# Reordering the final chunk's epilogue on ScalarE and VectorE: MLP layers of the first half against the previous chunk's layer norm

A Trainium2 kernel in raw Bass, reviewed for correctness before it was run.

## The reference

~~~python
import numpy as np
import jax
import jax.numpy as jnp
def _softmax(x, axis=-1):
    return jax.nn.softmax(x, axis=axis)
def _gelu(x):
    return jax.nn.gelu(x, approximate=True)
def _silu(x):
    return jax.nn.silu(x)
def _sigmoid(x):
    return jax.nn.sigmoid(x)
def _layernorm(x, axis=-1, eps=1e-05):
    m = jnp.mean(x, axis=axis, keepdims=True)
    v = jnp.var(x, axis=axis, keepdims=True)
    return (x - m) / jnp.sqrt(v + eps)
def _scatter_add(tgt, idx, src, axis=0):
    return tgt.at[idx].add(src)
def _segment_sum(src, seg, n):
    return jax.ops.segment_sum(src, seg, n)
kernel_name = 'mk_adj_resnorm_d1_adj_r2_ec4b5b'
def setup_inputs(seed: int=0):
    np.random.seed(seed)
    _w = jnp.asarray
    def _rec_inputs():
        import jax
        import jax.numpy as jnp
        _gk = jax.random.key(seed)
        x = -0.0005207 + 1.001 * jax.random.normal(jax.random.fold_in(_gk, 1), (4096, 128), jnp.float32)
        _a = jax.random.bernoulli(jax.random.fold_in(_gk, 2), 0.00195312, (4096, 4096))
        _a = jnp.logical_or(_a, jnp.swapaxes(_a, -1, -2))
        _a = jnp.logical_or(_a, jnp.eye(4096, dtype=bool))
        _af = _a.astype(jnp.float32)
        _af = _af * jax.random.uniform(jax.random.fold_in(_gk, 3), (4096, 4096), jnp.float32, 0.05, 1)
        adj = _af
        return (x, adj)
    x, adj = _rec_inputs()
    def _L0_gnn_setup():
        import jax, jax.numpy as jnp
        import numpy as np
        N = 4096
        D = 128
        L = 3
        def _cxin_conv(x, a, eps, W, b):
            ax = a @ x
            h = ax + (1.0 + eps[0]) * ax
            for i in range(L):
                h = jax.nn.relu(h @ W[i].T + b[i])
            return h
        key = jax.random.key(seed)
        ks = jax.random.split(key, 8)
        s = 1.0 / np.sqrt(D)
        return {'x1': jax.random.normal(ks[0], (N, D), jnp.float32), 'x2': jax.random.normal(ks[1], (N, D), jnp.float32), 'G1': jax.random.uniform(ks[2], (N, N), jnp.float32), 'G2': jax.random.uniform(ks[3], (N, N), jnp.float32), 'eps1': jnp.zeros((1,), jnp.float32), 'eps2': jnp.zeros((1,), jnp.float32), 'W1': jax.random.normal(ks[4], (L, D, D), jnp.float32) * s, 'b1': jnp.zeros((L, D), jnp.float32), 'W2': jax.random.normal(ks[5], (L, D, D), jnp.float32) * s, 'b2': jnp.zeros((L, D), jnp.float32), 'Wm': jax.random.normal(ks[6], (D, 2 * D), jnp.float32) * (1.0 / np.sqrt(2 * D)), 'bm': jnp.zeros((D,), jnp.float32)}
    _L0_gnn_all = _L0_gnn_setup()
    _L0_gnn_in = {k: v for k, v in _L0_gnn_all.items() if k in ('x2', 'eps1', 'eps2', 'W1', 'b1', 'W2', 'b2', 'Wm', 'bm')}
    del _L0_gnn_all
    return {'x': x, 'adj': adj, 'L0_gnn_x2': _L0_gnn_in['x2'], 'L0_gnn_eps1': _L0_gnn_in['eps1'], 'L0_gnn_eps2': _L0_gnn_in['eps2'], 'L0_gnn_W1': _L0_gnn_in['W1'], 'L0_gnn_b1': _L0_gnn_in['b1'], 'L0_gnn_W2': _L0_gnn_in['W2'], 'L0_gnn_b2': _L0_gnn_in['b2'], 'L0_gnn_Wm': _L0_gnn_in['Wm'], 'L0_gnn_bm': _L0_gnn_in['bm']}
def reference(x, adj, L0_gnn_x2, L0_gnn_eps1, L0_gnn_eps2, L0_gnn_W1, L0_gnn_b1, L0_gnn_W2, L0_gnn_b2, L0_gnn_Wm, L0_gnn_bm):
    import jax
    import jax.numpy as jnp
    def _L0_gnn_ref(x1, x2, G1, G2, eps1, eps2, W1, b1, W2, b2, Wm, bm):
        import jax, jax.numpy as jnp
        import numpy as np
        N = 4096
        D = 128
        L = 3
        def _cxin_conv(x, a, eps, W, b):
            ax = a @ x
            h = ax + (1.0 + eps[0]) * ax
            for i in range(L):
                h = jax.nn.relu(h @ W[i].T + b[i])
            return h
        out1 = _cxin_conv(x1, G1, eps1, W1, b1)
        out2 = _cxin_conv(x2, G2, eps2, W2, b2)
        merged = jnp.concatenate((out1, out2), axis=1)
        return merged @ Wm.T + bm
    x = _layernorm(x + _L0_gnn_ref(x, L0_gnn_x2, adj, adj, L0_gnn_eps1, L0_gnn_eps2, L0_gnn_W1, L0_gnn_b1, L0_gnn_W2, L0_gnn_b2, L0_gnn_Wm, L0_gnn_bm), axis=-1)
    return x
_drawn_inputs = setup_inputs
def setup_inputs(seed=0):
    import zlib
    import numpy as np
    out = dict(_drawn_inputs(seed))
    spreads = {'L0_gnn_b1': (0.0, 0.1), 'L0_gnn_b2': (0.0, 0.1), 'L0_gnn_bm': (0.0, 0.1)}
    factors = {}
    for name, (base, spread) in spreads.items():
        noise = np.random.default_rng([zlib.crc32(name.encode()), seed]).standard_normal(out[name].shape)
        drawn = base * np.exp(spread * noise) if base else spread * noise
        out[name] = jnp.asarray(drawn.astype(out[name].dtype))
    for name, factor in factors.items():
        out[name] = (out[name] * factor).astype(out[name].dtype)
    return out
~~~

## The kernel before

This version passed the check below.

~~~python
import concourse.bass as bass
from concourse import mybir
from contextlib import ExitStack
P = 128
def graph_layer_kernel(nc, xs, adj, eps, w1, b1, w2, b2, wm, bm, out):
    F32, F32R, BF16 = mybir.dt.float32, mybir.dt.float32r, mybir.dt.bfloat16
    ALU, ACT = mybir.AluOpType, mybir.ActivationFunctionType
    CHUNKS, GROUPS, _, _ = adj.shape
    _, N, D = xs.shape
    TILES = N // P
    GK = TILES // GROUPS
    CT = TILES // CHUNKS
    CW = CT * P
    HT = CT // 2
    HW = HT * P
    LAYERS = w1.shape[1]
    RAW, SPLIT = 4, 8
    LAST = CHUNKS - 1
    EPS = 1e-5
    WARM = 9
    out_tiles = out.rearrange("(p t) d -> p t d", p=P)
    out_chunks = out.rearrange("(p c t) d -> c p t d", p=P, t=CT)
    x_tiles = xs.rearrange("b (p t) d -> p b t d", p=P)
    ctx = ExitStack()
    with ctx:
        def sb(name, shape, dt=F32):
            return ctx.enter_context(nc.sbuf_tensor(name, shape, dt))
        def pb(name, shape):
            return ctx.enter_context(nc.psum_tensor(name, shape, F32))
        def sem(name):
            return ctx.enter_context(nc.semaphore(name))
        a_raw = sb("a_raw", [P, RAW, GK * CW])
        a_hi = sb("a_hi", [P, SPLIT, GK * CW], F32R)
        a_lo = sb("a_lo", [P, SPLIT, GK * CW], F32R)
        x_raw = sb("x_raw", [P, 2, TILES, D])
        x_hi = sb("x_hi", [P, 2, TILES, D], F32R)
        x_lo = sb("x_lo", [P, 2, TILES, D], F32R)
        w_raw = sb("w_raw", [P, 2 * LAYERS + 2, D])
        w_hi = sb("w_hi", [P, 2 * LAYERS, D], F32R)
        w_lo = sb("w_lo", [P, 2 * LAYERS, D], F32R)
        wm_parts = sb("wm_parts", [P, 2, 2, D], F32R)
        bias = sb("bias", [P, 2, LAYERS])
        eps_in = sb("eps_in", [P, 2])
        two_eps = sb("two_eps", [P, 2])
        bm_all = sb("bm_all", [P, D])
        var_eps = sb("var_eps", [P, 1])
        table_warm = sb("table_warm", [P, 1])
        pe_warm = sb("pe_warm", [P, CW], BF16)
        h = sb("h", [P, 2, CW])
        h_hi = sb("h_hi", [P, 2, CW], F32R)
        h_lo = sb("h_lo", [P, 2, CW], F32R)
        y = sb("y", [P, CT, D])
        y_out = sb("y_out", [P, CT, D])
        stats = sb("stats", [P, CT, 6])
        mean_var = sb("mean_var", [P, CT, 2])
        std = sb("std", [P, CT])
        rstd = sb("rstd", [P, CT])
        ps_ax = [pb(f"ps_ax{b}", [P, CW]) for b in range(2)]
        ps_z = [pb(f"ps_z{b}", [P, CW]) for b in range(2)]
        ps_m = pb("ps_m", [P, CT, 2, D])
        ps_ax_end = [pb(f"ps_ax_end{b}", [P, CW]) for b in range(2)]
        ps_m_end = ps_ax[0]
        x_landed = [sem(f"x_landed{g}") for g in range(GROUPS)]
        tile_landed = [sem(f"tile_landed{s}") for s in range(RAW * GK)]
        raw_landed = [sem(f"raw_landed{s}") for s in range(RAW)]
        w_landed = sem("w_landed")
        small_landed = sem("small_landed")
        bm_landed = sem("bm_landed")
        stored = sem("stored")
        last_stored = sem("last_stored")
        x_hi_ready = sem("x_hi_ready")
        x_lo_ready = sem("x_lo_ready")
        x_res_ready = sem("x_res_ready")
        w_hi_ready = sem("w_hi_ready")
        w_lo_ready = sem("w_lo_ready")
        const_ready = sem("const_ready")
        two_eps_ready = sem("two_eps_ready")
        pe_warm_ready = sem("pe_warm_ready")
        hi_ready = sem("hi_ready")
        lo_ready = sem("lo_ready")
        group_used = sem("group_used")
        ax_done = sem("ax_done")
        z_done = sem("z_done")
        h_ready = sem("h_ready")
        h_hi_ready = sem("h_hi_ready")
        h_lo_ready = sem("h_lo_ready")
        m_done = sem("m_done")
        y_hi_done = sem("y_hi_done")
        y_ready = sem("y_ready")
        stats_done = sem("stats_done")
        var_done = sem("var_done")
        std_done = sem("std_done")
        rstd_done = sem("rstd_done")
        y_out_ready = sem("y_out_ready")
        end_ax_ready = sem("end_ax_ready")
        end_h_ready = [sem(f"end_h_ready{u}") for u in range(HT)]
        end_z_done = [sem(f"end_z_done{u}") for u in range(HT)]
        def end_cols(u):
            return slice(HW + u * P, HW + (u + 1) * P)
        def split_count(c, g):
            return c * GROUPS + (TILES - GROUPS + g + 1)
        block = ctx.enter_context(nc.Block())
        @block.sync
        def _(sp):
            for g in range(GROUPS):
                tiles = slice(g * GK, (g + 1) * GK)
                sp.dma_start(x_raw[:, :, tiles, :], x_tiles[:, :, tiles, :]).then_inc(x_landed[g], 16)
                if g >= RAW:
                    sp.wait_ge(lo_ready, (g - RAW + 1) * GK)
                for k in range(GK):
                    sp.dma_start(a_raw[:, g % RAW, k * CW:(k + 1) * CW],
                                 adj[0, g, :, k * CW:(k + 1) * CW]).then_inc(tile_landed[g % RAW * GK + k], 16)
            with sp.Fori(1, LAST) as c:
                for g in range(GROUPS):
                    sp.wait_ge(lo_ready, split_count(c, g - RAW))
                    sp.dma_start(a_raw[:, g % RAW], adj[bass.ds(c, 1), g].rearrange("o p n -> p (o n)")).then_inc(raw_landed[g % RAW], 16)
            for g in range(GROUPS):
                sp.wait_ge(lo_ready, split_count(LAST, g - RAW))
                sp.dma_start(a_raw[:, g % RAW], adj[LAST, g]).then_inc(raw_landed[g % RAW], 16)
            for half in range(2):
                sp.wait_ge(y_out_ready, LAST + half + 1)
                tiles = slice(half * HT, (half + 1) * HT)
                sp.dma_start(out_chunks[LAST, :, tiles, :], y_out[:, tiles, :]).then_inc(last_stored, 16)
            sp.wait_ge(stored, 16 * LAST)
            sp.wait_ge(last_stored, 32)
        @block.gpsimd
        def _(pool):
            pool.wait_ge(x_hi_ready, 2)
            pool.dma_start(w_raw[:, 0:LAYERS], w1).then_inc(w_landed, 16)
            pool.dma_start(w_raw[:, LAYERS:2 * LAYERS], w2).then_inc(w_landed, 16)
            pool.dma_start(w_raw[:, 2 * LAYERS:], wm).then_inc(w_landed, 16)
            pool.dma_start(bias[:, 0], b1).then_inc(small_landed, 16)
            pool.dma_start(bias[:, 1], b2).then_inc(small_landed, 16)
            pool.dma_start(eps_in[:], eps[None, :].broadcast_to([P, 2])).then_inc(small_landed, 16)
            pool.dma_start(bm_all[:], bm[None, :].broadcast_to([P, D])).then_inc(bm_landed, 16)
            pool.wait_ge(bm_landed, 16)
            for c in range(CHUNKS):
                pool.wait_ge(x_lo_ready, (c + 1) * CT // GK)
                rows = x_raw[:, 0, c * CT:(c + 1) * CT, :]
                nc.gpsimd.tensor_tensor(rows, rows, bm_all[:, None, :].broadcast_to([P, CT, D]),
                                        ALU.add).then_inc(x_res_ready, 1)
            with pool.Fori(0, LAST) as c:
                pool.wait_ge(y_out_ready, c + 1)
                pool.dma_start(out_chunks[bass.ds(c, 1)].rearrange("o p t d -> p (o t d)"),
                               y_out[:].rearrange("p t d -> p (t d)")).then_inc(stored, 16)
        @block.scalar
        def _(act):
            def split_hi(c, g):
                act.wait_ge(raw_landed[g % RAW], (c * (GROUPS // RAW) + (g // RAW + 1 - GROUPS // RAW)) * 16)
                act.wait_ge(group_used, c * GROUPS + (g - SPLIT + 1))
                nc.scalar.activation(a_hi[:, g % SPLIT], a_raw[:, g % RAW], ACT.Copy).then_inc(hi_ready, 1)
            def ax_hi(s, last_group, w):
                for b in range(2):
                    if b == 0:
                        act.wait_ge(ax_done, s + 1)
                    else:
                        act.wait_ge(group_used, last_group)
                    nc.scalar.activation(h_hi[:, b, 0:w], ps_ax[b][:, 0:w], ACT.Copy,
                                         scale=two_eps[:, b:b + 1]).then_inc(h_hi_ready, 1)
            def relu(s, l, w):
                for b in range(2):
                    act.wait_ge(z_done, s * (2 * LAYERS) + (2 * l + b + 1))
                    nc.scalar.activation(h[:, b, 0:w], ps_z[b][:, 0:w], ACT.Relu,
                                         bias=bias[:, b, l:l + 1]).then_inc(h_ready, 1)
            def std_dev(s, tiles):
                act.wait_ge(var_done, s + 1)
                nc.scalar.activation(std[:, tiles], mean_var[:, tiles, 1], ACT.Sqrt,
                                     bias=var_eps[:]).then_inc(std_done, 1)
            act.wait_ge(const_ready, 1)
            nc.scalar.activation(table_warm[:], var_eps[:], ACT.Sqrt)
            for g in range(GROUPS):
                tiles = slice(g * GK, (g + 1) * GK)
                act.wait_ge(x_landed[g], 16)
                nc.scalar.activation(x_hi[:, :, tiles, :], x_raw[:, :, tiles, :], ACT.Copy).then_inc(x_hi_ready, 1)
                for k in range(GK):
                    act.wait_ge(tile_landed[g % RAW * GK + k], (g // RAW + 1) * 16)
                    if g >= SPLIT and k == 0:
                        act.wait_ge(group_used, g - SPLIT + 1)
                    cols = slice(k * CW, (k + 1) * CW)
                    nc.scalar.activation(a_hi[:, g % SPLIT, cols], a_raw[:, g % RAW, cols],
                                         ACT.Copy).then_inc(hi_ready, 1)
                if g == GROUPS - 2:
                    act.wait_ge(w_landed, 48)
                    nc.scalar.activation(w_hi[:], w_raw[:, 0:2 * LAYERS], ACT.Copy)
                    nc.scalar.activation(wm_parts[:, :, 0, :], w_raw[:, 2 * LAYERS:], ACT.Copy).then_inc(w_hi_ready, 1)
                    act.wait_ge(small_landed, 48)
                    act.wait_ge(two_eps_ready, 1)
            with act.Fori(1, LAST) as c:
                split_hi(c, 0)
                split_hi(c, 1)
                ax_hi(c - 1, c * GROUPS, CW)
                for l in range(LAYERS):
                    split_hi(c, 2 * l + 2)
                    split_hi(c, 2 * l + 3)
                    relu(c - 1, l, CW)
                for g in range(2 * LAYERS + 2, 2 * LAYERS + 7):
                    split_hi(c, g)
                std_dev(c - 1, slice(0, CT))
                for g in range(2 * LAYERS + 7, GROUPS):
                    split_hi(c, g)
            split_hi(LAST, 0)
            split_hi(LAST, 1)
            ax_hi(LAST - 1, LAST * GROUPS, CW)
            for l in range(LAYERS):
                for g in range(4 * l + 2, 4 * l + 6) if l else (2, 3):
                    split_hi(LAST, g - 2 * bool(l))
                relu(LAST - 1, l, CW)
            for g in range(4 * LAYERS, GROUPS - 2):
                split_hi(LAST, g)
            act.wait_ge(m_done, LAST)
            ax_hi(LAST, LAST * GROUPS + GROUPS // 2, HW)
            split_hi(LAST, GROUPS - 2)
            split_hi(LAST, GROUPS - 1)
            relu(LAST, 0, HW)
            std_dev(LAST - 1, slice(0, CT))
            for l in range(1, LAYERS):
                relu(LAST, l, HW)
            for b in range(2):
                if b == 0:
                    std_dev(LAST, slice(0, HT))
                for l in range(LAYERS):
                    act.wait_ge(end_z_done[0], b * LAYERS + l + 1)
                    nc.scalar.activation(h[:, b, end_cols(0)], ps_z[0][:, 0:P], ACT.Relu,
                                         bias=bias[:, b, l:l + 1]).then_inc(end_h_ready[0], 1)
            std_dev(LAST + 1, slice(HT, CT))
        @block.vector
        def _(dve):
            def split_lo(c, g):
                dve.wait_ge(hi_ready, split_count(c, g))
                nc.vector.tensor_tensor(a_lo[:, g % SPLIT], a_raw[:, g % RAW], a_hi[:, g % SPLIT].bitcast(F32),
                                        ALU.subtract).then_inc(lo_ready, 1)
            def ax_lo(s, w):
                for b in range(2):
                    dve.wait_ge(h_hi_ready, s * (2 * LAYERS + 2) + (b + 1))
                    nc.vector.scalar_tensor_tensor(out=h_lo[:, b, 0:w], in0=ps_ax[b][:, 0:w],
                                                   scalar=two_eps[:, b:b + 1], in1=h_hi[:, b, 0:w].bitcast(F32),
                                                   op0=ALU.mult, op1=ALU.subtract).then_inc(h_lo_ready, 1)
            def split_h(s, l, w):
                for b in range(2):
                    n = 2 * l + b + 1
                    dve.wait_ge(h_ready, s * (2 * LAYERS) + n)
                    nc.vector.tensor_copy(h_hi[:, b, 0:w], h[:, b, 0:w]).then_inc(h_hi_ready, 1)
                    dve.wait_ge(h_hi_ready, s * (2 * LAYERS + 2) + (2 + n))
                    nc.vector.tensor_tensor(h_lo[:, b, 0:w], h[:, b, 0:w], h_hi[:, b, 0:w].bitcast(F32),
                                            ALU.subtract).then_inc(h_lo_ready, 1)
            def norm_sum(s, rows, tiles):
                dve.wait_ge(m_done, s + 1)
                nc.vector.tensor_tensor(y[:, tiles, :], ps_m[:, tiles, 0, :], rows, ALU.add).then_inc(y_hi_done, 1)
                dve.wait_ge(y_hi_done, s + 1)
                nc.vector.tensor_tensor(y[:, tiles, :], ps_m[:, tiles, 1, :], y[:, tiles, :], ALU.add).then_inc(y_ready, 1)
            def norm_stats(s, tiles):
                dve.wait_ge(y_ready, s + 1)
                for t in range(tiles.start, tiles.stop):
                    last = nc.vector.bn_stats(stats[:, t, :], y[:, t, :])
                last.then_inc(stats_done, 1)
            def norm_var(tiles):
                for t in range(tiles.start, tiles.stop):
                    last = nc.vector.bn_aggr(mean_var[:, t, :], stats[:, t, :])
                last.then_inc(var_done, 1)
            def norm_apply(s, tiles):
                dve.wait_ge(std_done, s + 1)
                nc.vector.reciprocal(rstd[:, tiles], std[:, tiles]).then_inc(rstd_done, 1)
                dve.wait_ge(rstd_done, s + 1)
                for t in range(tiles.start, tiles.stop):
                    last = nc.vector.tensor_scalar(y_out[:, t, :], y[:, t, :], mean_var[:, t, 0:1], rstd[:, t:t + 1],
                                                   ALU.subtract, ALU.mult)
                last.then_inc(y_out_ready, 1)
            ALL, HALF, OTHER_HALF = slice(0, CT), slice(0, HT), slice(HT, CT)
            nc.vector.memset(pe_warm[:], 0.0).then_inc(pe_warm_ready, 1)
            nc.vector.memset(var_eps[:], EPS).then_inc(const_ready, 1)
            for g in range(GROUPS):
                tiles = slice(g * GK, (g + 1) * GK)
                dve.wait_ge(x_hi_ready, g + 1)
                nc.vector.tensor_tensor(x_lo[:, :, tiles, :], x_raw[:, :, tiles, :], x_hi[:, :, tiles, :].bitcast(F32),
                                        ALU.subtract).then_inc(x_lo_ready, 1)
                for k in range(GK):
                    dve.wait_ge(hi_ready, g * GK + k + 1)
                    cols = slice(k * CW, (k + 1) * CW)
                    nc.vector.tensor_tensor(a_lo[:, g % SPLIT, cols], a_raw[:, g % RAW, cols],
                                            a_hi[:, g % SPLIT, cols].bitcast(F32), ALU.subtract).then_inc(lo_ready, 1)
                if g == GROUPS - 2:
                    dve.wait_ge(w_hi_ready, 1)
                    nc.vector.tensor_tensor(w_lo[:], w_raw[:, 0:2 * LAYERS], w_hi[:].bitcast(F32), ALU.subtract)
                    nc.vector.tensor_tensor(wm_parts[:, :, 1, :], w_raw[:, 2 * LAYERS:],
                                            wm_parts[:, :, 0, :].bitcast(F32), ALU.subtract).then_inc(w_lo_ready, 1)
                if g == GROUPS - 3:
                    dve.wait_ge(small_landed, 48)
                    nc.vector.tensor_scalar(two_eps[:], eps_in[:], 1.0, 1.0, ALU.add, ALU.add).then_inc(two_eps_ready, 1)
            dve.wait_ge(two_eps_ready, 1)
            dve.wait_ge(x_res_ready, CHUNKS)
            with dve.Fori(1, LAST) as c:
                split_lo(c, 0)
                split_lo(c, 1)
                ax_lo(c - 1, CW)
                for l in range(LAYERS):
                    split_lo(c, 2 * l + 2)
                    split_lo(c, 2 * l + 3)
                    split_h(c - 1, l, CW)
                for g in range(2 * LAYERS + 2, 2 * LAYERS + 5):
                    split_lo(c, g)
                norm_sum(c - 1, x_raw[:, 0, bass.ds((c - 1) * CT, CT), :], ALL)
                norm_stats(c - 1, ALL)
                dve.wait_ge(stats_done, c)
                split_lo(c, 2 * LAYERS + 5)
                norm_var(ALL)
                split_lo(c, 2 * LAYERS + 6)
                norm_apply(c - 1, ALL)
                for g in range(2 * LAYERS + 7, GROUPS - 1):
                    split_lo(c, g)
                dve.wait_ge(stored, c * 16)
                split_lo(c, GROUPS - 1)
            split_lo(LAST, 0)
            split_lo(LAST, 1)
            ax_lo(LAST - 1, CW)
            for l in range(LAYERS):
                for g in range(4 * l + 2, 4 * l + 6) if l else (2, 3):
                    split_lo(LAST, g - 2 * bool(l))
                split_h(LAST - 1, l, CW)
            for g in range(4 * LAYERS, GROUPS - 2):
                split_lo(LAST, g)
            ax_lo(LAST, HW)
            split_lo(LAST, GROUPS - 2)
            split_lo(LAST, GROUPS - 1)
            split_h(LAST, 0, HW)
            norm_sum(LAST - 1, x_raw[:, 0, (LAST - 1) * CT:LAST * CT, :], ALL)
            norm_stats(LAST - 1, ALL)
            dve.wait_ge(stats_done, LAST)
            norm_var(ALL)
            split_h(LAST, 1, HW)
            norm_apply(LAST - 1, ALL)
            split_h(LAST, 2, HW)
            for b in range(2):
                dve.wait_ge(ax_done, LAST + 2 + b)
                nc.vector.tensor_scalar(h[:, b, HW:], ps_ax_end[b][:, 0:HW], two_eps[:, b:b + 1], None,
                                        ALU.mult).then_inc(end_ax_ready, 1)
                for l in range(LAYERS):
                    if b == 0 and l == 0:
                        norm_sum(LAST, x_raw[:, 0, LAST * CT:LAST * CT + HT, :], HALF)
                        norm_stats(LAST, HALF)
                        dve.wait_ge(stats_done, LAST + 1)
                        norm_var(HALF)
                    if b == 0 and l == 1:
                        dve.wait_ge(stored, LAST * 16)
                        norm_apply(LAST, HALF)
                    dve.wait_ge(end_z_done[1], b * LAYERS + l + 1)
                    nc.vector.tensor_scalar(h[:, b, end_cols(1)], ps_z[1][:, 0:P], bias[:, b, l:l + 1], 0.0,
                                            ALU.add, ALU.max).then_inc(end_h_ready[1], 1)
            dve.wait_ge(m_done, LAST + 2)
            nc.vector.tensor_tensor(y[:, OTHER_HALF, :], ps_m_end[:, 0:HW].rearrange("p (t d) -> p t d", d=D),
                                    x_raw[:, 0, LAST * CT + HT:, :], ALU.add).then_inc(y_ready, 1)
            norm_stats(LAST + 1, OTHER_HALF)
            dve.wait_ge(stats_done, LAST + 2)
            norm_var(OTHER_HALF)
            norm_apply(LAST + 1, OTHER_HALF)
        @block.tensor
        def _(pe):
            def matmul3(dst, w_parts, m_parts, start, stop):
                (wh, wl), (mh, ml) = w_parts, m_parts
                nc.tensor.matmul(dst, wh, mh, start=start, stop=False)
                nc.tensor.matmul(dst, wl, mh, start=False, stop=False)
                return nc.tensor.matmul(dst, wh, ml, start=False, stop=stop)
            def adj_branch(ps, b, g, t0, tiles, w):
                for k in range(tiles):
                    t = t0 + k
                    cols = slice(k * w, (k + 1) * w)
                    last = matmul3(ps[b][:, 0:w], (x_hi[:, b, t, :], x_lo[:, b, t, :]),
                                   (a_hi[:, g % SPLIT, cols], a_lo[:, g % SPLIT, cols]), t == 0, t == TILES - 1)
                return last
            def adj_pair(c, l):
                halves = isinstance(c, int) and c == LAST
                tiles, w = (2 * GK, HW) if halves else (GK, CW)
                groups = GROUPS // 2 if halves else GROUPS
                for b in range(2):
                    if l == 0:
                        pe.wait_ge(h_lo_ready, (c - 1) * (2 * LAYERS + 2) + (b + 1))
                    for g in (2 * l, 2 * l + 1):
                        if b == 0:
                            pe.wait_ge(lo_ready, split_count(c, g))
                        last = adj_branch(ps_ax, b, g, g * tiles, tiles, w)
                        if b == 1:
                            last.then_inc(group_used, 1)
                        elif g == groups - 1:
                            last.then_inc(ax_done, 1)
            def layer(s, l, w):
                for b in range(2):
                    pe.wait_ge(h_lo_ready, s * (2 * LAYERS + 2) + (2 * l + b + 1))
                    i = b * LAYERS + l
                    matmul3(ps_z[b][:, 0:w], (w_hi[:, i, :], w_lo[:, i, :]), (h_hi[:, b, 0:w], h_lo[:, b, 0:w]),
                            True, True).then_inc(z_done, 1)
            def merge(s, tiles):
                pe.wait_ge(h_lo_ready, s * (2 * LAYERS + 2) + (2 * LAYERS + 2))
                for t in range(tiles):
                    cols = slice(t * P, (t + 1) * P)
                    dst = ps_m[:, t].rearrange("p a d -> p (a d)")
                    for b in range(2):
                        wm_b = wm_parts[:, b].rearrange("p a d -> p (a d)")
                        nc.tensor.matmul(dst, h_hi[:, b, cols], wm_b, start=b == 0, stop=False)
                        last = nc.tensor.matmul(dst, h_lo[:, b, cols], wm_b, start=False, stop=b == 1)
                last.then_inc(m_done, 1)
            PAIRS = GROUPS // 2
            pe.wait_ge(pe_warm_ready, 1)
            for _ in range(WARM):
                nc.tensor.matmul(ps_z[0][:], pe_warm[:, 0:P], pe_warm[:], start=True, stop=True)
            for t in range(TILES - 2 * GK):
                g, k = divmod(t, GK)
                cols = slice(k * CW, (k + 1) * CW)
                hi, lo = a_hi[:, g % SPLIT, cols], a_lo[:, g % SPLIT, cols]
                if k == 0:
                    pe.wait_ge(x_lo_ready, g + 1)
                pe.wait_ge(hi_ready, t + 1)
                for b in range(2):
                    nc.tensor.matmul(ps_ax[b][:], x_hi[:, b, t, :], hi, start=t == 0, stop=False)
                    nc.tensor.matmul(ps_ax[b][:], x_lo[:, b, t, :], hi, start=False, stop=False)
                pe.wait_ge(lo_ready, t + 1)
                for b in range(2):
                    last = nc.tensor.matmul(ps_ax[b][:], x_hi[:, b, t, :], lo, start=False, stop=False)
                if k == GK - 1:
                    last.then_inc(group_used, 1)
            pe.wait_ge(x_lo_ready, GROUPS)
            pe.wait_ge(lo_ready, TILES)
            for b in range(2):
                for g in (GROUPS - 2, GROUPS - 1):
                    last = adj_branch(ps_ax, b, g, g * GK, GK, CW)
                    if b == 1:
                        last.then_inc(group_used, 1)
                if b == 0:
                    last.then_inc(ax_done, 1)
            pe.wait_ge(w_lo_ready, 1)
            with pe.Fori(1, LAST) as c:
                adj_pair(c, 0)
                for l in range(LAYERS):
                    layer(c - 1, l, CW)
                    adj_pair(c, l + 1)
                merge(c - 1, CT)
                for l in range(LAYERS + 1, PAIRS):
                    adj_pair(c, l)
            for l in range(LAYERS):
                adj_pair(LAST, l)
                layer(LAST - 1, l, CW)
            adj_pair(LAST, LAYERS)
            merge(LAST - 1, CT)
            def end_layer(b, l):
                for u in range(HT):
                    if l == 0:
                        pe.wait_ge(end_ax_ready, b + 1)
                    else:
                        pe.wait_ge(end_h_ready[u], b * LAYERS + l)
                    nc.tensor.matmul(ps_z[u][:, 0:P], w_raw[:, b * LAYERS + l, :], h[:, b, end_cols(u)],
                                     start=True, stop=True).then_inc(end_z_done[u], 1)
            def end_merge(b):
                for u in range(HT):
                    pe.wait_ge(end_h_ready[u], (b + 1) * LAYERS)
                    last = nc.tensor.matmul(ps_m_end[:, u * D:(u + 1) * D], h[:, b, end_cols(u)],
                                            w_raw[:, 2 * LAYERS + b, :], start=b == 0 and u == 0,
                                            stop=b == 1 and u == HT - 1)
                return last
            half_pairs = [(g, g + 1) for g in range(GROUPS // 2, GROUPS, 2)]
            for l, pair in enumerate(half_pairs):
                for g in pair:
                    pe.wait_ge(lo_ready, split_count(LAST, g))
                    last = adj_branch(ps_ax_end, 0, g, (g - GROUPS // 2) * 2 * GK, 2 * GK, HW)
                if l < LAYERS:
                    layer(LAST, l, HW)
                else:
                    last.then_inc(ax_done, 1)
                    merge(LAST, HT)
            for l, pair in enumerate(half_pairs):
                for g in pair:
                    last = adj_branch(ps_ax_end, 1, g, (g - GROUPS // 2) * 2 * GK, 2 * GK, HW)
                if l < LAYERS:
                    end_layer(0, l)
                else:
                    last.then_inc(ax_done, 1)
            end_merge(0)
            for l in range(LAYERS):
                end_layer(1, l)
            end_merge(1).then_inc(m_done, 1)
def kernel(x, adj, L0_gnn_x2, L0_gnn_eps1, L0_gnn_eps2, L0_gnn_W1, L0_gnn_b1, L0_gnn_W2, L0_gnn_b2, L0_gnn_Wm,
           L0_gnn_bm):
    import numpy as np
    import concourse.bacc as bacc
    from concourse.bass_utils import run_bass_kernel_spmd
    n, d = x.shape
    tiles, chunk_tiles, groups = n // P, 4, 16
    chunks, group_tiles, half_tiles = tiles // chunk_tiles, tiles // groups, chunk_tiles // 2
    by_tile = np.asarray(adj).reshape(P, chunks, chunk_tiles, P, tiles).transpose(1, 4, 3, 2, 0)
    blocks = np.empty((chunks, groups, P, group_tiles * chunk_tiles * P), adj.dtype)
    blocks[:-1] = (by_tile[:-1].reshape(chunks - 1, groups, group_tiles, P, chunk_tiles, P)
                   .transpose(0, 1, 3, 2, 4, 5).reshape(blocks[:-1].shape))
    blocks[-1] = (by_tile[-1].reshape(groups // 2, 2 * group_tiles, P, 2, half_tiles, P)
                  .transpose(3, 0, 2, 1, 4, 5).reshape(blocks[-1].shape))
    layers = lambda w: np.asarray(w).transpose(2, 0, 1)
    arrays = {
        "xs": np.stack([np.asarray(x), np.asarray(L0_gnn_x2)]),
        "adj": blocks,
        "eps": np.concatenate([np.asarray(L0_gnn_eps1), np.asarray(L0_gnn_eps2)]),
        "w1": layers(L0_gnn_W1),
        "b1": np.asarray(L0_gnn_b1).T,
        "w2": layers(L0_gnn_W2),
        "b2": np.asarray(L0_gnn_b2).T,
        "wm": np.asarray(L0_gnn_Wm).reshape(d, 2, d).transpose(2, 1, 0),
        "bm": np.asarray(L0_gnn_bm),
    }
    arrays = {f"in_{k}": np.ascontiguousarray(v) for k, v in arrays.items()}
    nc = bacc.Bacc("TRN2", target_bir_lowering=False, num_devices=1)
    args = [nc.dram_tensor(k, v.shape, mybir.dt.from_np(v.dtype), kind="ExternalInput").ap() for k, v in arrays.items()]
    out = nc.dram_tensor("out", (n, d), mybir.dt.float32, kind="ExternalOutput").ap()
    graph_layer_kernel(nc, *args, out)
    r = run_bass_kernel_spmd(nc, [arrays], core_ids=[0])
    return r.results[0]["out"]
~~~

## The change

The last adjacency chunk is processed in two halves, and the MLP layers of its first half compete on ScalarE and VectorE with the layer norm of chunk 6. The change runs layer 1's ReLU and hi/lo split right after layer 0's, and runs layer 2's split before the norm is applied, so that TensorE gets its next operands sooner. A VectorE wait on `y_out_ready` is added before the last chunk's sums are written into `y`. The group loops of the last chunk are also rewritten with a plainer range.

~~~diff
--- before.py
+++ after.py
@@ -201,20 +201,21 @@
             split_hi(LAST, 0)
             split_hi(LAST, 1)
             ax_hi(LAST - 1, LAST * GROUPS, CW)
             for l in range(LAYERS):
-                for g in range(4 * l + 2, 4 * l + 6) if l else (2, 3):
-                    split_hi(LAST, g - 2 * bool(l))
+                for g in range(max(2, 4 * l), 4 * l + 4):
+                    split_hi(LAST, g)
                 relu(LAST - 1, l, CW)
             for g in range(4 * LAYERS, GROUPS - 2):
                 split_hi(LAST, g)
             act.wait_ge(m_done, LAST)
             ax_hi(LAST, LAST * GROUPS + GROUPS // 2, HW)
             split_hi(LAST, GROUPS - 2)
             split_hi(LAST, GROUPS - 1)
             relu(LAST, 0, HW)
+            relu(LAST, 1, HW)
             std_dev(LAST - 1, slice(0, CT))
-            for l in range(1, LAYERS):
+            for l in range(2, LAYERS):
                 relu(LAST, l, HW)
             for b in range(2):
                 if b == 0:
                     std_dev(LAST, slice(0, HT))
@@ -312,30 +313,32 @@
             split_lo(LAST, 0)
             split_lo(LAST, 1)
             ax_lo(LAST - 1, CW)
             for l in range(LAYERS):
-                for g in range(4 * l + 2, 4 * l + 6) if l else (2, 3):
-                    split_lo(LAST, g - 2 * bool(l))
+                for g in range(max(2, 4 * l), 4 * l + 4):
+                    split_lo(LAST, g)
                 split_h(LAST - 1, l, CW)
             for g in range(4 * LAYERS, GROUPS - 2):
                 split_lo(LAST, g)
             ax_lo(LAST, HW)
             split_lo(LAST, GROUPS - 2)
             split_lo(LAST, GROUPS - 1)
             split_h(LAST, 0, HW)
+            split_h(LAST, 1, HW)
             norm_sum(LAST - 1, x_raw[:, 0, (LAST - 1) * CT:LAST * CT, :], ALL)
             norm_stats(LAST - 1, ALL)
             dve.wait_ge(stats_done, LAST)
             norm_var(ALL)
-            split_h(LAST, 1, HW)
+            for l in range(2, LAYERS):
+                split_h(LAST, l, HW)
             norm_apply(LAST - 1, ALL)
-            split_h(LAST, 2, HW)
             for b in range(2):
                 dve.wait_ge(ax_done, LAST + 2 + b)
                 nc.vector.tensor_scalar(h[:, b, HW:], ps_ax_end[b][:, 0:HW], two_eps[:, b:b + 1], None,
                                         ALU.mult).then_inc(end_ax_ready, 1)
                 for l in range(LAYERS):
                     if b == 0 and l == 0:
+                        dve.wait_ge(y_out_ready, LAST)
                         norm_sum(LAST, x_raw[:, 0, LAST * CT:LAST * CT + HT, :], HALF)
                         norm_stats(LAST, HALF)
                         dve.wait_ge(stats_done, LAST + 1)
                         norm_var(HALF)
~~~

## The check

The check is the build for the chip, then a run in the instruction-level simulator with its race detector on. The run must end, and the outputs must be finite and agree with the reference within bounds. The ways it can end:

A. it passes
B. a data race: two accesses to the same memory (SBUF, PSUM or DRAM) that nothing orders, a PSUM bank conflict among them
C. a semaphore race: a wait that different increments can meet, or an increment or clear that is not ordered with a wait and can change what the wait sees
D. deadlock or hang: instructions wait on each other for ever, whether the build finds the cycle, the simulator stops, or the run times out
E. NaN or inf turns up in an output or on the way
F. wrong values: finite, but they differ from the reference by more than the check allows
G. a read of memory that was never written or still holds another tile's data, or an access out of bounds
H. the build refuses the kernel: no space, an operand or instruction that the hardware rules do not allow, or a check of the builder such as low-precision accumulation
I. the chip stops the program with an error

## The review, before the run

The constants are CHUNKS=8, GROUPS=16, GK=2, CT=4, HT=2, HW=256, LAYERS=3 and LAST=7.

**Group loops.** The old code gave (2,3), then 6..9 minus 2 = 4..7, then 10..13 minus 2 = 8..11. `range(max(2, 4 * l), 4 * l + 4)` gives 2..3, 4..7 and 8..11. The order is identical on both engines, followed by 12, 13 and later 14, 15. The counts of `hi_ready`, `lo_ready` and `raw_landed` do not change.

**Deadlock across ACT, DVE and PE.**
- ACT now runs relu 0, relu 1, `std_dev(6)`, relu 2.
- DVE runs split_h 0, split_h 1, norm_sum/stats/var(6), split_h 2, `norm_apply(6)`.
- PE runs layer 0, 1 and 2 between adjacency pairs, then `merge(LAST, HT)`.
- relu 1 needs `z_done` 45 and 46 from layer 1. Layer 1 needs `h_lo_ready` 59 and 60 from split_h 0, which DVE issues earlier.
- `std_dev(6)` needs `var_done` 7. DVE produces it after split_h 1, which depends only on relu 1, ahead of `std_dev(6)` on ACT.
- split_h 2 needs relu 2, which follows `std_dev(6)`. That norm_var precedes split_h 2 on DVE.
- `norm_apply(6)` needs `std_done` 7, which comes before relu 2.
- There is no cycle.

**`ps_m` reused by the final merge (the riskiest buffer).** `merge(LAST, HT)` overwrites tiles 0..1, which `norm_sum(LAST - 1)` reads. It waits for `h_lo_ready` 7*8+8=64, the second branch of split_h 2. DVE issues split_h 2 after norm_sum(6), and `dve.wait_ge(y_ready, s + 1)` has already seen that read complete. Moving split_h 2 ahead of `norm_apply` keeps it behind the PSUM read. This also excludes a bank conflict.

**`y`, `mean_var` and `rstd` reused by the last half (least trusted).** Previously split_h 2 sat between `norm_apply(6)` and `norm_sum(LAST)`. Its own wait on `h_hi_ready` showed that the apply had completed. That is gone, and VectorE program order alone does not close a hazard. The new `dve.wait_ge(y_out_ready, LAST)` replaces it. The loop contributes 6 increments (c=1..6) and `norm_apply(6)` the seventh, carried by its last `tensor_scalar`. The value 7 therefore means that every read of `y`, `mean_var` and `rstd` is finished. The wait precedes the writes to `y`, `stats`, `mean_var` and, later, `rstd`. The `tensor_scalar` into `h[:, b, HW:]` that precedes the wait touches none of these.

**`y_out`.** The c=6 trip waits for `stored` 96 before `norm_apply(6)`. `dve.wait_ge(stored, LAST * 16)` still precedes `norm_apply(LAST, HALF)`.

**`stats` and `std`.** DVE's wait for `std_done` 7 follows `var_done` 7, so the bn_aggr reads of `stats` are done. `std_dev(LAST)` waits for `var_done` 8, after the `rstd_done` wait, so the reciprocal has already read `std`.

**`h`, `h_hi`, `h_lo`, `ps_z`.** relu 1 overwrites `h[:, b]` only after `z_done` of layer 1. That layer waited for both splits of the same branch. split_h 1 overwrites `h_hi` and `h_lo` only after relu 1, hence after layer 1's matmuls. Layer 2 writes `ps_z[b]` after split_h 1 of that branch, hence after relu 1 read it. `end_layer(0, 0)` follows the final merge, hence relu 2.

**Semaphore sharing.** `h_hi_ready` is incremented by ACT and DVE. `ax_hi(LAST)` still waits for `m_done` 7, behind all 56 earlier increments, and the remaining six come from DVE in order. `y_out_ready` has one incrementing engine and only `>=` waits.

**Other counts.** `m_done` reaches 7 after merge(6) and 8 after the final first-half merge. `ax_done` is 8 after the first half, then 9 and 10. These agree with the waits.

**Numerics, shapes and build.** No operand, dtype or arithmetic order within an output changes. The total of eight PSUM banks is untouched.

A 95%, B 2%, C 0.5%, D 1%, E 0.3%, F 0.5%, G 0.3%, H 0.3%, I 0.1%.
Forecast: A.

## The result

The version passed the check.

## An earlier try

An earlier version of this change failed with a data race:

~~~text
RaceCondition: Single-core race (core 0)
WRITE(y) without proper synchronization with prior op READ(y) which is DVE instruction #379, but this WRITE is only synchronized with DVE instructions through #378.
Prior Instruction I-1055 : DVE TensorScalarPtr wait:S[rstd_done]>=7 out=[dt.float32@y_out_set:[[512, 128], [1, 128]]] in=[dt.float32@y_set:[[512, 128], [1, 128]], dt.float32@mean_var_set:[[8, 128], [1, 1]], dt.float32@rstd_set:[[4, 128], [1, 1]]] op0=AluOpType.subtract reverse0=False op1=AluOpType.mult reverse1=False apply_transpose=False is_tensor_scalar_addr=False is_scalar_tensor_tensor=False is_tensor_tensor_scan=False negate_second_output=False 
Current Instruction I-1062 : DVE TensorTensor wait:S[m_done]>=8 out=[dt.float32@y_set:[[512, 128], [1, 256]]] in=[dt.float32@ps_m_set:[[1024, 128], [256, 2], [1, 128]], dt.float32@x_raw_set+3584:[[8192, 128], [1, 256]]] op=AluOpType.add  update:S[y_hi_done]++1
~~~

From that version to this one:

~~~diff
--- before.py
+++ after.py
@@ -337,6 +337,7 @@
                                         ALU.mult).then_inc(end_ax_ready, 1)
                 for l in range(LAYERS):
                     if b == 0 and l == 0:
+                        dve.wait_ge(y_out_ready, LAST)
                         norm_sum(LAST, x_raw[:, 0, LAST * CT:LAST * CT + HT, :], HALF)
                         norm_stats(LAST, HALF)
                         dve.wait_ge(stats_done, LAST + 1)
~~~

## Which parts matter

Each of these was run through the same check:

- the change without its part at lines 205 to 206 (from `for g in range(4 * l + 2, 4 * l + 6) if l else (2, 3):`) of the kernel before: passed the check
- the change without its part at lines 215 to 216 (from `std_dev(LAST - 1, slice(0, CT))`) of the kernel before: deadlocked ("DeadlockException: Deadlock detected! / simulate(): machine quiescent with 64 timeline(s) still parked — deadlock: /   core 0 I-1023: parked on SemWait { wait: SyncWait { sync_type: semaphore, id: 146, ant_name: Some("h_ready"), wait_mode: sem_ge_imm, wait_value: Some(45), wait_reg: None }, receive_overhead_ns: 7 }")
- the change without its part at lines 338 to 338 (from `norm_sum(LAST, x_raw[:, 0, LAST * CT:LAST * CT + HT, :], HALF)`) of the kernel before: failed with a data race ("RaceCondition: Single-core race (core 0) / WRITE(y) without proper synchronization with prior op READ(y) which is DVE instruction #379, but this WRITE is only synchronized with DVE instructions through #378. / Prior Instruction I-1055 : DVE TensorScalarPtr wait:S[rstd_done]>=7 out=[dt.float32@y_out_set:[[512, 128], [1, 128]]] in=[dt.float32@y_set:[[512, 128], [1, 128]], dt.float32@mean_var_set:[[8, 128], [1, 1]], dt.float32@rstd_set:[[4, 128], [1, 1]]] op0=AluOpType.subtract reverse0=False op1=AluOpType.mult reverse1=False apply_transpose=False is_tensor")

## Why

The change rests on three orderings. Two of them are settled by runs.

**`y` between chunk 6 and the first half of the last chunk.** The four `tensor_scalar` reads in `norm_apply(LAST - 1, ALL)` come before the first add of `norm_sum(LAST, ..., HALF)`, which writes `y`. In the kernel before, `split_h(LAST, 2, HW)` stood between them. Its `tensor_copy` increments `h_hi_ready`, and VectorE then waits on that value, so the apply was known to be complete.

The change moves that split ahead of the apply. The waits that remain do not help:
- `m_done` 8 depends on `h_lo_ready` 7*8+8=64, which now comes from a split issued before the apply.
- `ax_done` 9 is incremented by TensorE and depends on nothing VectorE does after the apply.
- `dve.wait_ge(stored, LAST * 16)` stands at l == 1, after `y` has been rewritten.

The new `dve.wait_ge(y_out_ready, LAST)` closes the gap. Loop trips c=1..6 give six increments and `norm_apply(6)` gives the seventh, on its last `tensor_scalar`. The earlier try and the run without this line both fail on a WRITE(y) that is not ordered after a READ(y) under `wait:S[rstd_done]>=7`; the message of the earlier try, which is printed further, shows that write under `wait:S[m_done]>=8`.

Only that first add was exposed. The wait on `y_hi_done` right after it covers the later writes to `stats`, `mean_var` and `rstd`.

**ScalarE order against VectorE order.** VectorE issues `split_h(LAST, 1, HW)` and only later `norm_var(ALL)`, which raises `var_done` to 7. ScalarE issues `relu(LAST, 1, HW)` and only then `std_dev(LAST - 1, ...)`, which waits for that 7.

With the ScalarE part left out, `std_dev` stands before relu 1. VectorE then parks at split_h 1 on `h_ready` 7*6+3=45, with its `norm_var` still to come. ScalarE, by code order, parks at `std_dev` on `var_done` 7, with relu 1, the source of 45, still to come. The run deadlocked, and its message names `h_ready` at 45. ScalarE's position is read from the code and is not printed.

For layer 2 the orders agree: `norm_var(6)` precedes split_h 2, and `std_dev(6)` precedes relu 2.

**`ps_m`.** `merge(LAST, HT)` overwrites tiles 0..1, which `norm_sum(6)` reads. It waits for `h_lo_ready` 64 from split_h 2. That split stands after `norm_sum` and `norm_stats`, whose `dve.wait_ge(y_ready, s + 1)` shows that both adds are done. Had split_h 2 gone ahead of `norm_sum` as well, the present ScalarE order would deadlock, since relu 2 follows `std_dev(6)`; with relu 2 moved ahead too, the merge would no longer be ordered behind those reads (neither was run).

**Group ranges.** Old and new forms both give 2..3, 4..7 and 8..11. Leaving out the ScalarE rewrite passed, which agrees. The VectorE rewrite and the moves of `split_h` were not left out in any run shown. No run shown measures whether the new order is faster.

## On a chip

No chip run is shown, so the pass leaves open whether the real timing meets the intended overlap and whether engines sharing PSUM stay clear of each other there; the PSUM page of the Trainium skill says a collision on a bank and quadrant raises an error status and can corrupt data. Nothing shown tells whether the unordered `y` access of the earlier try would have given wrong values on a chip.

## The review in hindsight

The review was right, and two steps decided it. The first asked what the moved `split_h` had been doing besides its own work: "Its own wait on `h_hi_ready` showed that the apply had completed. That is gone". It then counted the replacement wait to exactly 7. The earlier try and the run without that line show this was the real hazard.

The second was the deadlock walk, which listed both engines' orders and placed `norm_var` "after split_h 1, which depends only on relu 1, ahead of `std_dev(6)` on ACT". The run with the ScalarE part left out deadlocks on exactly that dependency.

It ranked `ps_m` as riskiest and `y` as least trusted. No run shown took away the ordering on `ps_m`. It notes that the new wait also precedes the writes to `stats`, `mean_var` and `rstd`. That is true, but the `y_hi_done` wait would have covered them anyway, so only the first write to `y` needed the line.

## What to carry to other kernels

When an instruction is moved on one engine, look for the wait that moved with it: a semaphore round trip may have been the only proof that an unrelated earlier read was finished. The simulator's race detector does not accept program order on VectorE as that proof, and the Trainium skill's VectorE page says, of read-after-write rather than of the write-after-read seen here, that its pipeline drain does not make it safe on the same engine. When two engines hand work back and forth, reorder both sides together and list each side's sequence, since changing one alone can turn a valid order into a cycle.
